# A change to a kernel

A Trainium2 kernel in Tile for eight cores. Each change is traced through the code before it is run; then its result is given, and at the end why.

## The inputs

The reference program's inputs, by name, type and shape, before any split over the cores:

~~~text
x: bfloat16 [16, 256, 256]
ctx_1024: bfloat16 [16, 120, 256]
g_xattn: bfloat16 [1]
g_ffn: bfloat16 [1]
L0_xattn_pe: bfloat16 [512, 64]
L0_xattn_W_in: bfloat16 [256, 256]
L0_xattn_b_in: bfloat16 [256]
L0_xattn_g_ln: bfloat16 [256]
L0_xattn_beta_ln: bfloat16 [256]
L0_xattn_Wp1: bfloat16 [64, 320]
L0_xattn_bp1: bfloat16 [320]
L0_xattn_Wp2: bfloat16 [320, 256]
L0_xattn_bp2: bfloat16 [256]
L0_xattn_a: bfloat16 [1]
L0_xattn_g1: bfloat16 [256]
L0_xattn_be1: bfloat16 [256]
L0_xattn_W1a: bfloat16 [256, 512]
L0_xattn_b1a: bfloat16 [512]
L0_xattn_W1b: bfloat16 [512, 256]
L0_xattn_b1b: bfloat16 [256]
L0_xattn_g2: bfloat16 [256]
L0_xattn_be2: bfloat16 [256]
L0_xattn_W2a: bfloat16 [256, 512]
L0_xattn_b2a: bfloat16 [512]
L0_xattn_W2b: bfloat16 [512, 256]
L0_xattn_b2b: bfloat16 [256]
L0_ffn_Wm: bfloat16 [256, 256]
L0_ffn_bm: bfloat16 [256]
L0_ffn_expert_emb: bfloat16 [32, 16]
L0_ffn_W1: bfloat16 [16, 32, 128]
L0_ffn_b1: bfloat16 [16, 128]
L0_ffn_W2: bfloat16 [16, 128, 32]
L0_ffn_b2: bfloat16 [16, 32]
L0_ffn_Wo: bfloat16 [256, 256]
L0_ffn_bo: bfloat16 [256]
~~~

## The kernel

This version passes the check below.

~~~python
import ml_dtypes
import numpy as np
import concourse.bass as bass
import concourse.tile as tile
from concourse import mybir
FP = mybir.dt.float32
BF = mybir.dt.bfloat16
ALU = mybir.AluOpType
ACT = mybir.ActivationFunctionType
AX = mybir.AxisListType
EPS = 1e-5
S = 120
U = 182
UH = 91
def input_shard_spec():
    return {
        "x": (None, ("core_a", "core_b", "hbm"), None),
        "ctx_1024": (("core_a", "core_b", "hbm"), None, None),
    }
def _tables():
    i128 = np.eye(128, dtype=np.float32)
    j120 = np.zeros((128, 120), np.float32)
    for s in range(120):
        j120[s, 119 - s] = 1.0
    red = np.tile(np.eye(32, dtype=np.float32), (4, 1))
    band = np.zeros((128, 2, 32), np.float32)
    for u in range(U):
        for l in range(32):
            if 0 <= u - 2 * l < S:
                band[u % UH, u // UH, l] = 1.0
    rmask = np.zeros((128, 4), np.float32)
    for p in range(128):
        rmask[p, p // 32] = 1.0
    mask8 = np.zeros((128, 8), np.float32)
    sel_a = np.zeros((128, 128), np.float32)
    for p in range(128):
        rr, s, e, hg = p // 64, (p // 32) % 2, (p // 2) % 16, p % 2
        mask8[p, s * 4 + 2 * rr + hg] = 1.0
        sel_a[e, p] = 1.0
    sel_b = np.zeros((128, 128), np.float32)
    gmask = np.zeros((128, 2, 4), np.float32)
    for p in range(128):
        sel_b[p // 8, p] = 1.0
        gmask[p, p % 2, (p // 2) % 4] = 1.0
    redt = np.zeros((128, 128), np.float32)
    for d in range(32):
        redt[d, d::32] = 1.0
    parts = dict(I128=i128, J120=j120, RED=red, BAND=band.reshape(128, 64), RM=rmask, M8=mask8,
                 SA=sel_a, SB=sel_b, GM=gmask.reshape(128, 8), REDT=redt)
    offs, o = {}, 0
    for k, v in parts.items():
        offs[k] = (o, v.shape[1])
        o += v.shape[1]
    cst = np.concatenate(list(parts.values()), axis=1).astype(ml_dtypes.bfloat16)
    tt = np.zeros((8, UH, 4), np.float32)
    for r in range(8):
        for u in range(U):
            t = 64 * r - 119 + u
            tt[r, u % UH, u // UH] = max(t, 0)
            tt[r, u % UH, 2 + u // UH] = 0.5 if t >= 0 else 0.0
    return cst, offs, tt
def kernel(tc, ins, outs):
    nc = tc.nc
    out = outs[0]
    I = {k.replace("L0_", ""): v[tuple(slice(None) for _ in v.shape)] for k, v in ins.items()}
    cst_np, offs, tt_np = _tables()
    cst_d = nc.inline_tensor(cst_np, name="cst_tab")
    tt_d = nc.inline_tensor(tt_np, name="t_tab")
    one_d = nc.inline_tensor(np.ones((1, 4096), ml_dtypes.bfloat16), name="one_tab")
    hank_d = nc.dram_tensor("hank", [U, 256], BF)
    gate_a = [nc.dram_tensor(f"gate_a{i}", [128, 256], BF) for i in range(2)]
    gate_b = [nc.dram_tensor(f"gate_b{i}", [128, 256], BF) for i in range(2)]
    pid = nc.partition_id()
    V, A, G_, PE = nc.vector, nc.scalar, nc.gpsimd, nc.tensor
    with (
        tc.sbuf_pool(name="c", bufs=1) as cp,
        tc.sbuf_pool(name="w", bufs=2) as wp,
        tc.psum_pool(name="ps", bufs=1) as pp,
    ):
        ORDERED = {mybir.EngineType.PE, mybir.EngineType.Activation, mybir.EngineType.DVE}
        manual = tc.manual_schedule(engines=ORDERED | {mybir.EngineType.SP, mybir.EngineType.Pool})
        manual.__enter__()
        def big(name, dt=FP, cols=1024):
            return pp.tile([128, cols], dt, name=name, tag="big", bufs=2)
        def sm(name, dt=FP, cols=512, tag="sm"):
            return pp.tile([128, cols], dt, name=name, tag=tag, bufs=2 if tag == "sm" else 1)
        def T(shape, dt, name, **kw):
            return cp.tile(shape, dt, name=name, **kw)
        def W(shape, dt, name, tag=None, **kw):
            return wp.tile(shape, dt, name=name, tag=tag or name, **kw)
        ncst = cst_np.shape[1]
        cst = T([128, ncst], BF, "cst")
        nc.sync.dma_start(out=cst[:], in_=cst_d[:])
        C = {k: cst[:, o : o + n] for k, (o, n) in offs.items()}
        I128, J120, RED = C["I128"], C["J120"], C["RED"]
        BAND = C["BAND"].rearrange("p (a l) -> p a l", a=2)
        pe_sb = T([128, 4, 64], BF, "pe_sb")
        A.dma_start(out=pe_sb[:], in_=I["xattn_pe"].rearrange("(n p) d -> p n d", p=128))
        wp1 = T([65, 320], BF, "wp1")
        G_.dma_start(out=wp1[:64], in_=I["xattn_Wp1"])
        G_.dma_start(out=wp1[64:65], in_=I["xattn_bp1"].unsqueeze(0))
        ctx = T([S, 2, 256], BF, "ctx")
        nc.sync.dma_start(out=ctx[:], in_=I["ctx_1024"].rearrange("b s c -> s b c"))
        w_in = T([128, 2, 256], BF, "w_in")
        A.dma_start(out=w_in[:], in_=I["xattn_W_in"].rearrange("(k p) c -> p k c", p=128))
        rows = T([1, 1536], BF, "rows")
        pos = [0]
        def row(name, n, eng):
            r = rows[:, pos[0] : pos[0] + n]
            pos[0] += n
            eng.dma_start(out=r, in_=I[name].unsqueeze(0))
            return r
        b_in = row("xattn_b_in", 256, A)
        wp2 = T([128, 3, 256], BF, "wp2")
        G_.dma_start(out=wp2[:, 0:2, :], in_=I["xattn_Wp2"][0:256].rearrange("(n p) c -> p n c", p=128))
        a_bc = T([128, 1], BF, "a_bc")
        nc.sync.dma_start(out=a_bc[:], in_=I["xattn_a"].unsqueeze(0).to_broadcast([128, 1]))
        tt = T([UH, 4], FP, "tt")
        nc.sync.dma_start(out=tt[:], in_=tt_d[bass.ds(pid, 1)].squeeze(0))
        nc.sync.dma_start(out=wp2[:64, 2, :], in_=I["xattn_Wp2"][256:320])
        bp2 = row("xattn_bp2", 256, nc.sync)
        x_sb = T([128, 4, 256], BF, "x_sb")
        xv = I["x"].rearrange("b l c -> (b l) c").rearrange("(n p) c -> p n c", p=128)
        G_.dma_start(out=x_sb[:], in_=xv)
        g_bc = T([UH, 256], BF, "g_bc")
        A.dma_start(out=g_bc[:], in_=I["xattn_g_ln"].unsqueeze(0).to_broadcast([UH, 256]))
        def wload(name, k, n, eng):
            t = T([128, k, n], BF, name)
            eng.dma_start(out=t[:], in_=I[name].rearrange("(k p) c -> p k c", p=128))
            return t
        w1a = wload("xattn_W1a", 2, 512, G_)
        cols = T([128, 5, 2], BF, "cols")
        cn = {}
        def col(i, n, eng=nc.sync):
            eng.dma_start(
                out=cols[:, i, :], in_=I[n].rearrange("(k p) -> p k", p=128), allow_slow_non_contiguous=True
            )
            cn[n] = cols[:, i, :]
        bmT = T([32, 8], BF, "bmT")
        G_.dma_start(out=bmT[:], in_=I["ffn_bm"].rearrange("(h d) -> d h", d=32), allow_slow_non_contiguous=True)
        emb = T([32, 16], BF, "emb")
        G_.dma_start(out=emb[:], in_=I["ffn_expert_emb"])
        bn = T([16, 160], BF, "bn")
        G_.dma_start(out=bn[:, 0:128], in_=I["ffn_b1"])
        G_.dma_start(out=bn[:, 128:160], in_=I["ffn_b2"])
        col(4, "ffn_bm", G_)
        col(2, "xattn_g2", G_)
        col(3, "xattn_be2", G_)
        def bcast(name, eng, p=128, n=256):
            t = T([p, n], BF, name + "_bc")
            eng.dma_start(out=t[:], in_=I[name].unsqueeze(0).to_broadcast([p, n]))
            return t
        col(0, "xattn_g1")
        col(1, "xattn_be1")
        b1a = row("xattn_b1a", 512, nc.sync)
        bt4 = T([128, 64], BF, "bt4")
        for ci in range(4):
            nc.sync.dma_start(
                out=bt4[32 * ci : 32 * ci + 32, :],
                in_=I["xattn_beta_ln"][64 * ci : 64 * ci + 64].unsqueeze(0).to_broadcast([32, 64]),
            )
        w1b = wload("xattn_W1b", 4, 256, A)
        b1b_bc = bcast("xattn_b1b", nc.sync)
        b2b_bc = bcast("xattn_b2b", nc.sync)
        gx = bcast("g_xattn", nc.sync, n=1)
        gf = bcast("g_ffn", nc.sync, n=1)
        w2a = wload("xattn_W2a", 2, 512, nc.sync)
        b2a = row("xattn_b2a", 512, nc.sync)
        peT = T([65, 640], BF, "peT")
        V.memset(peT[0:64, 0:128], 0.0)
        V.memset(peT[64:65, :], 1.0)
        ones = T([128, 256], BF, "ones")
        V.memset(ones[:], 1.0)
        twos = T([1, 128], BF, "twos")
        V.memset(twos[:], 2.0)
        mhalf = T([128, 4], FP, "mhalf")
        V.memset(mhalf[:], -0.5)
        zmine = T([128, 512], BF, "zmine")
        V.memset(zmine[96:128, :], 0.0)
        def rstd(dst, var, n, p=128, mul=1.0, eps=EPS, tag=""):
            t = W([128, 4], FP, f"ve{tag}")
            V.tensor_scalar(out=t[:p, :n], in0=var, scalar1=mul, scalar2=eps, op0=ALU.mult, op1=ALU.add)
            G_.tensor_tensor(out=dst, in0=t[:p, :n], in1=mhalf[:p, :n], op=ALU.pow)
        def stats(src_of, n, p=128, tag=""):
            st = W([128, 4, 6], FP, f"st{tag}")
            mv = W([128, 4, 2], FP, f"mv{tag}")
            for t in range(n):
                V.bn_stats(out=st[:p, t, :], in_=src_of(t))
            for t in range(n):
                V.bn_aggr(out=mv[:p, t, :], in_=st[:p, t, :])
            return mv
        fbf = {n: T([128, 512], BF, n + "bf") for n in ("f1", "f2")}
        for t in fbf.values():
            G_.memset(t[:], 0.0)
        def fold(w, g, be, b, name, tag="sm"):
            wf = T([128, 2, 512], BF, name + "f")
            bp = sm(name + "bp", tag=tag)
            for k in range(2):
                V.tensor_scalar(out=wf[:, k, :], in0=w[:, k, :], scalar1=g[:, k : k + 1], scalar2=None, op0=ALU.mult)
                PE.matmul(bp[:1, :], lhsT=be[:, k : k + 1], rhs=w[:, k, :], start=(k == 0), stop=False)
            PE.matmul(bp[:1, :], lhsT=ones[0:1, 0:1], rhs=b, start=False, stop=True)
            bf = fbf[name]
            A.copy(out=bf[0:1, :], in_=bp[:1, :])
            return wf, bf
        pt = sm("pt", BF)
        for n in range(4):
            PE.transpose(out=pt[:64, 128 * n : 128 * n + 128], in_=pe_sb[:, n, :], identity=I128)
        V.tensor_copy(out=peT[0:64, 128:640], in_=pt[:64, 0:512])
        ctxT = T([128, 2, 2, S], BF, "ctxT")
        tp = sm("tp", BF, 480)
        tpv = tp[:].rearrange("p (b k s) -> p b k s", b=2, k=2)
        for b in range(2):
            for k in range(2):
                PE.transpose(out=tpv[:, b, k, :], in_=ctx[:, b, 128 * k : 128 * k + 128], identity=J120[:S, :])
        A.copy(out=ctxT[:], in_=tpv)
        stx = T([128, 4, 6], FP, "stx")
        mvx = T([128, 4, 2], FP, "mvx")
        hv = big("hv")
        hT = W([128, 3, U], BF, "hT", tag="h10", bufs=1)
        hth = W([128, 3, U], BF, "hth", tag="h11", bufs=1)
        hvs = [hv[:, 0:U], hv[:, 256 : 256 + U], hv[:, 512 : 512 + U]]
        for m in range(3):
            mm = 128 if m < 2 else 64
            PE.matmul(
                hvs[m][:mm], lhsT=wp1[:, 128 * m : 128 * m + mm], rhs=peT[:, bass.ds(pid * 64 + 9, U)],
                start=True, stop=True,
            )
        for m in range(3):
            mm = 128 if m < 2 else 64
            A.activation(out=hth[:mm, m, :], in_=hvs[m][:mm], func=ACT.Tanh, scale=0.5)
            V.scalar_tensor_tensor(
                out=hT[:mm, m, :], in0=hth[:mm, m, :], scalar=1.0, in1=hvs[m][:mm], op0=ALU.add, op1=ALU.mult
            )
            for t in ((0,), (1,), (2, 3))[m]:
                V.bn_stats(out=stx[:, t, :], in_=x_sb[:, t, :])
        for t in range(4):
            V.bn_aggr(out=mvx[:, t, :], in_=stx[:, t, :])
        ea = T([128, 1], FP, "ea")
        A.activation(out=ea[:], in_=a_bc[:], func=ACT.Exp)
        win = T([UH, 2], FP, "win")
        V.tensor_scalar(out=win[:], in0=tt[:, 0:2], scalar1=ea[:UH], scalar2=-1.0, op0=ALU.mult, op1=ALU.mult)
        A.activation(out=win[:], in_=win[:], func=ACT.Exp)
        V.tensor_tensor(out=win[:], in0=win[:], in1=tt[:, 2:4], op=ALU.mult)
        zp = sm("zp")
        zv = zp[:S].rearrange("p (b c) -> p b c", b=2)
        for b in range(2):
            for k in range(2):
                PE.matmul(zv[:, b, :], lhsT=ctxT[:, b, k, :], rhs=w_in[:, k, :], start=(k == 0), stop=False)
            PE.matmul(zv[:, b, :], lhsT=ones[0:1, :S], rhs=b_in, start=False, stop=True)
        x1 = T([128, 4, 256], FP, "x1")
        xr = x1
        xc = T([128, 4, 256], BF, "xc")
        rs1 = T([128, 4], FP, "rs1")
        rs2 = T([128, 4], FP, "rs2")
        rstd(rs2[:], mvx[:, :, 1], 4, mul=1.0 + EPS, eps=EPS * EPS)
        mvz = stats(lambda b: zv[:, b, :], 2, p=S)
        rsz = W([128, 4], FP, "rs")
        rstd(rsz[:S, :2], mvz[:S, :2, 1], 2, p=S)
        rstd(rs1[:], mvx[:, :, 1], 4)
        wh = W([UH, 2, 256], BF, "wh", tag="xT0", bufs=1)
        whg = W([UH, 2, 256], BF, "whg", tag="xT1", bufs=1)
        hp2 = sm("hp2")
        for a in range(2):
            o = hp2[:UH, 256 * a : 256 * a + 256]
            for m in range(3):
                mm = 128 if m < 2 else 64
                PE.matmul(o, lhsT=hT[:mm, m, UH * a : UH * a + UH], rhs=wp2[:mm, m, :], start=(m == 0), stop=False)
            PE.matmul(o, lhsT=twos[:, :UH], rhs=bp2, start=False, stop=True)
        for a in range(2):
            o = hp2[:UH, 256 * a : 256 * a + 256]
            V.scalar_tensor_tensor(
                out=whg[:, a, :], in0=o, scalar=win[:, a : a + 1], in1=g_bc[:], op0=ALU.mult, op1=ALU.mult
            )
            nc.sync.dma_start(out=hank_d[UH * a : UH * a + UH, :], in_=whg[:, a, :])
        for b in range(2):
            V.tensor_scalar(
                out=zmine[:S, 256 * b : 256 * b + 256], in0=zv[:, b, :], scalar1=mvz[:S, b, 0:1],
                scalar2=rsz[:S, b : b + 1], op0=ALU.subtract, op1=ALU.mult,
            )
        for a in range(2):
            A.activation(
                out=wh[:, a, :], in_=hp2[:UH, 256 * a : 256 * a + 256], func=ACT.Copy, scale=win[:, a : a + 1]
            )
        w1af, b1af = fold(w1a, cn["xattn_g1"], cn["xattn_be1"], b1a, "f1")
        zn = T([128, 8, 512], BF, "zn", tag="mk", bufs=5)
        with tc.collective(replica_groups=[list(range(8))], shared_outs=[zn[:]], sems=1) as cc:
            (recv,) = cc.sems
            cc.remote_dma_broadcast_einops(zn[:], zmine[:], remote_sem=recv, repeat="R p f -> S p R f")
            cc.wait_inc(recv, 16, acquire=[zn[:]])
        znv = zn[:].rearrange("p r (j c) -> p (r j) c", j=2)
        hk = T([S, 32, 256], BF, "hk", tag="A", bufs=1)
        for q in range(2):
            nc.sync.dma_start(
                out=hk[:, 16 * q : 16 * q + 16, :],
                in_=bass.AP(hank_d, 32 * q * 256, [[256, S], [512, 16], [1, 256]]),
            )
        hb = sm("hb", FP, 64)
        for ci in range(4):
            for a in range(2):
                PE.matmul(
                    hb[32 * ci : 32 * ci + 32, :], lhsT=BAND[:UH, a, :], rhs=wh[:, a, 64 * ci : 64 * ci + 64],
                    start=(a == 0), stop=(a == 1),
                )
        Hb = T([128, 64], FP, "Hb")
        w2b = wload("xattn_W2b", 4, 256, nc.sync)
        wm = wload("ffn_Wm", 2, 256, nc.sync)
        W1r = T([64, 16, 128], BF, "W1r")
        for r in range(2):
            nc.sync.dma_start(out=W1r[32 * r : 32 * r + 32], in_=I["ffn_W1"].rearrange("e d i -> d e i"))
        W2r = T([128, 4, 4, 32], BF, "W2r")
        for ej in range(4):
            nc.sync.dma_start(out=W2r[:, :, ej, :], in_=I["ffn_W2"][4 * ej : 4 * ej + 4].rearrange("e i d -> i e d"))
        W1s = T([128, 4, 128], BF, "W1s")
        for ej in range(4):
            nc.sync.dma_start(
                out=W1s[32 * ej : 32 * ej + 32], in_=I["ffn_W1"][4 * ej : 4 * ej + 4].rearrange("e d i -> d e i")
            )
        wo = wload("ffn_Wo", 2, 256, nc.sync)
        bo_bc = bcast("ffn_bo", nc.sync)
        def flip(src, dstT, n, tag="sm"):
            tp = sm("ft", BF, 256 * n, tag)
            tv = tp[:].rearrange("p (k t) -> p k t", k=2)
            for t in range(n):
                for k in range(2):
                    PE.transpose(
                        out=tv[:, k, 128 * t : 128 * t + 128], in_=src[:, t, 128 * k : 128 * k + 128], identity=I128
                    )
            A.copy(out=dstT, in_=tv)
        def hidden_bias(bf, alt=False):
            vs = []
            for p in range(2):
                v = sm("v") if alt else big("v", FP, 512)
                vv = v[:].rearrange("p (m t) -> p m t", m=2)
                for mi in range(2):
                    m = 2 * p + mi
                    PE.matmul(
                        vv[:, mi, :], lhsT=bf[:, 128 * m : 128 * m + 128], rhs=ones[:], start=(mi == 0), stop=False,
                        skip_group_check=True,
                    )
                vs.append(vv)
            return vs
        def hidden_mm(vs, p, xT, wf, tag=""):
            vv = vs[p]
            for mi in range(2):
                m = 2 * p + mi
                for k in range(2):
                    PE.matmul(
                        vv[:, mi, :], lhsT=wf[:, k, 128 * m : 128 * m + 128], rhs=xT[:, k, :], start=False,
                        stop=(k == 1), skip_group_check=True,
                    )
            th = W([128, 2, 256], BF, f"th{tag}")
            A.activation(out=th[:], in_=vv, func=ACT.Tanh, scale=0.5)
            return th
        def hidden_act(vs, p, th, hT_out):
            V.scalar_tensor_tensor(
                out=hT_out[:, 2 * p : 2 * p + 2], in0=th[:], scalar=1.0, in1=vs[p], op0=ALU.add, op1=ALU.mult
            )
        def hidden(vs, xT, wf, hT_out, tag=""):
            for p in range(2):
                hidden_act(vs, p, hidden_mm(vs, p, xT, wf, tag), hT_out)
        def ffn_out(hT_in, w, n=2, tag="sm"):
            o = sm("fo", tag=tag)
            for t in range(n):
                ov = o[:, 256 * t : 256 * t + 256]
                for m in range(4):
                    PE.matmul(
                        ov, lhsT=hT_in[:, m, 128 * t : 128 * t + 128], rhs=w[:, m, :], start=(m == 0), stop=(m == 3)
                    )
            return o[:].rearrange("p (t c) -> p t c", t=2)
        for t in range(4):
            V.tensor_scalar(
                out=xc[:, t, :], in0=x_sb[:, t, :], scalar1=mvx[:, t, 0:1], scalar2=rs2[:, t : t + 1],
                op0=ALU.subtract, op1=ALU.mult,
            )
        xT = [W([128, 2, 256], BF, "xT", tag=f"xT{i}", bufs=1) for i in range(2)]
        h1 = [W([128, 4, 256], BF, "h1", tag=f"h1{i}", bufs=1) for i in range(2)]
        for hf in range(2):
            flip(xc[:, 2 * hf : 2 * hf + 2, :], xT[hf][:], 2)
            if hf == 0:
                V.tensor_tensor(out=Hb[:], in0=hb[:], in1=bt4[:], op=ALU.mult)
                V.tensor_scalar(out=w1b[:], in0=w1b[:], scalar1=0.5, scalar2=None, op0=ALU.mult)
        for hf in range(2):
            hidden(hidden_bias(b1af), xT[hf], w1af, h1[hf], hf)
        tg = T([128, 2], FP, "tg")
        A.activation(out=tg[:, 0:1], in_=gx[:], func=ACT.Tanh)
        A.activation(out=tg[:, 1:2], in_=gf[:], func=ACT.Tanh)
        w2af, b2af = fold(w2a, cn["xattn_g2"], cn["xattn_be2"], b2a, "f2", tag="acc")
        er = sm("er", tag="sf")
        PE.matmul(er[:, 0:16], lhsT=C["REDT"][:32], rhs=emb[:], start=True, stop=True)
        PE.matmul(er[:, 32:40], lhsT=C["REDT"][:32], rhs=bmT[:], start=True, stop=True)
        PE.matmul(er[:, 48:64], lhsT=bn[:, 0:128], rhs=I128[:16, :16], start=True, stop=True)
        PE.matmul(er[:, 64:192], lhsT=C["SA"][:16], rhs=bn[:, 0:128], start=True, stop=True)
        PE.matmul(er[:, 192:224], lhsT=C["SB"][:16], rhs=bn[:, 128:160], start=True, stop=True)
        for t in range(4):
            V.tensor_scalar(
                out=x1[:, t, :], in0=x_sb[:, t, :], scalar1=mvx[:, t, 0:1], scalar2=rs1[:, t : t + 1],
                op0=ALU.subtract, op1=ALU.mult,
            )
        B4 = [128, 4, 256]
        V.tensor_tensor(out=x1[:], in0=x1[:], in1=b1b_bc[:].unsqueeze(1).to_broadcast(B4), op=ALU.add)
        for hf in range(2):
            V.tensor_tensor(
                out=xr[:, 2 * hf : 2 * hf + 2, :], in0=ffn_out(h1[hf], w1b), in1=x1[:, 2 * hf : 2 * hf + 2, :],
                op=ALU.add,
            )
        yp = big("yp")
        ypv = yp[:].rearrange("p (g b) -> p g b", b=16)
        for g in range(64):
            for ci in range(4):
                c = 64 * ci + g
                PE.matmul(
                    ypv[32 * ci : 32 * ci + 32, g, :], lhsT=hk[:, :, c], rhs=znv[:S, :, c], start=True, stop=True
                )
        V.tensor_scalar(out=w2b[:], in0=w2b[:], scalar1=tg[:, 0:1], scalar2=0.5, op0=ALU.mult, op1=ALU.mult)
        b2bf = T([128, 256], FP, "b2bf")
        V.tensor_scalar(out=b2bf[:], in0=b2b_bc[:], scalar1=tg[:, 0:1], scalar2=None, op0=ALU.mult)
        xb = T([128, 4, 256], FP, "xb")
        V.tensor_tensor(out=xb[:], in0=x_sb[:], in1=b2bf[:].unsqueeze(1).to_broadcast(B4), op=ALU.add)
        EB = T([128, 16, 4], BF, "EB")
        V.tensor_tensor(
            out=EB[:], in0=er[:, 0:16].unsqueeze(2).to_broadcast([128, 16, 4]),
            in1=C["RM"].unsqueeze(1).to_broadcast([128, 16, 4]), op=ALU.mult,
        )
        wmr = T([128, 2, 4, 128], BF, "wmr")
        bmc = T([128, 2], FP, "bmc")
        V.tensor_copy(out=bmc[:], in_=cn["ffn_bm"])
        bmr = T([128, 8], FP, "bmr")
        V.tensor_copy(out=bmr[:], in_=er[:, 32:40])
        b1c = T([128, 16], FP, "b1c")
        V.tensor_copy(out=b1c[:], in_=er[:, 48:64])
        B1m = T([128, 8, 128], BF, "B1m")
        V.tensor_tensor(
            out=B1m[:], in0=er[:, 64:192].unsqueeze(1).to_broadcast([128, 8, 128]),
            in1=C["M8"].unsqueeze(2).to_broadcast([128, 8, 128]), op=ALU.mult,
        )
        B2d = T([128, 2, 4, 32], BF, "B2d")
        V.tensor_tensor(
            out=B2d[:].rearrange("p a b d -> p (a b) d"), in0=er[:, 192:224].unsqueeze(1).to_broadcast([128, 8, 32]),
            in1=C["GM"].unsqueeze(2).to_broadcast([128, 8, 32]), op=ALU.mult,
        )
        for i in range(4):
            h = 4 * (i % 2) + 2 + i // 2
            G_.tensor_copy(
                out=wmr[:, :, i, :].rearrange("p k (a d) -> p k a d", a=4),
                in_=wm[:, :, 32 * h : 32 * h + 32].unsqueeze(2).to_broadcast([128, 2, 4, 32]),
            )
        Y = T([128, 16, 64], BF, "Y")
        ypt = yp[:].rearrange("p (g b) -> p b g", b=16)
        for q in range(2):
            V.tensor_tensor(
                out=Y[:, 8 * q : 8 * q + 8, :], in0=ypt[:, 8 * q : 8 * q + 8, :],
                in1=Hb[:].unsqueeze(1).to_broadcast([128, 8, 64]), op=ALU.add,
            )
        wof = T([128, 2, 256], BF, "wof")
        G_.tensor_scalar(out=wof[:], in0=wo[:], scalar1=tg[:, 1:2], scalar2=None, op0=ALU.mult)
        bof = T([128, 256], FP, "bof")
        G_.tensor_scalar(out=bof[:], in0=bo_bc[:], scalar1=tg[:, 1:2], scalar2=None, op0=ALU.mult)
        manual.__exit__(None, None, None)
        manual = tc.manual_schedule(engines=ORDERED | {mybir.EngineType.SP, mybir.EngineType.Pool})
        manual.__enter__()
        Gall = T([128, 2, 4, 2, 512], BF, "Gall", tag="A", bufs=1)
        def front(hf, F):
            tag = ("acc", "sf")[hf]
            dz = sm("dz", tag=tag)
            dzv = dz[:].rearrange("p (t c) -> p t c", t=2)
            for j in range(4):
                for ci in range(4):
                    PE.matmul(
                        dzv[32 * j : 32 * j + 32, :, 64 * ci : 64 * ci + 64],
                        lhsT=I128[:, 32 * ci : 32 * ci + 32],
                        rhs=Y[:].rearrange("p (t j) g -> p t j g", j=4)[:, 2 * hf : 2 * hf + 2, j, :],
                        start=True, stop=True,
                    )
            y = W([128, 2, 256], FP, "y")
            V.tensor_tensor(out=y[:], in0=dzv, in1=xr[:, 2 * hf : 2 * hf + 2, :], op=ALU.mult)
            yield
            mv = stats(lambda t: y[:, t, :], 2, tag=hf)
            rs = W([128, 4], FP, f"rs{hf}")
            rstd(rs[:, :2], mv[:, :2, 1], 2, tag=hf)
            x2 = W([128, 2, 256], FP, "x2")
            vv = hidden_bias(b2af, alt=hf == 1)
            yield
            yn = W([128, 2, 256], BF, "yn", tag=f"yn{hf}", bufs=1)
            for t in range(2):
                V.tensor_scalar(
                    out=yn[:, t, :], in0=y[:, t, :], scalar1=mv[:, t, 0:1], scalar2=rs[:, t : t + 1],
                    op0=ALU.subtract, op1=ALU.mult,
                )
            yT = W([128, 2, 256], BF, "yT", tag=f"xT{hf}", bufs=1)
            flip(yn, yT[:], 2, tag)
            yield
            V.scalar_tensor_tensor(
                out=x2[:], in0=y[:], scalar=tg[:, 0:1], in1=xb[:, 2 * hf : 2 * hf + 2, :], op0=ALU.mult, op1=ALU.add
            )
            h2 = W([128, 4, 256], BF, "h2", tag=f"h1{hf}", bufs=1)
            ths = [hidden_mm(vv, p, yT, w2af, hf) for p in range(2)]
            yield
            for p in range(2):
                hidden_act(vv, p, ths[p], h2)
            yield
            V.tensor_tensor(out=x2[:], in0=ffn_out(h2, w2b, tag=tag), in1=x2[:], op=ALU.add)
            yield
            mv = stats(lambda t: x2[:, t, :], 2, tag=hf)
            rs = W([128, 4], FP, f"rs{hf}")
            rstd(rs[:, :2], mv[:, :2, 1], 2, tag=hf)
            yield
            x3 = W([128, 2, 256], BF, "x3", tag=f"yn{hf}", bufs=1)
            for t in range(2):
                V.tensor_scalar(
                    out=x3[:, t, :], in0=x2[:, t, :], scalar1=mv[:, t, 0:1], scalar2=rs[:, t : t + 1],
                    op0=ALU.subtract, op1=ALU.mult,
                )
            x3T = W([128, 2, 256], BF, "x3T", tag=f"xT{hf}", bufs=1)
            flip(x3, x3T[:], 2, tag)
            yield
            tp = sm("tps", tag=tag)
            tpv = tp[:].rearrange("p (m t) -> p m t", m=2)
            for m in range(2):
                for k in range(2):
                    PE.matmul(
                        tpv[:, m, :], lhsT=wm[:, k, 128 * m : 128 * m + 128], rhs=x3T[:, k, :], start=(k == 0), stop=(k == 1)
                    )
            tT = W([128, 2, 256], BF, "tT")
            for m in range(2):
                A.activation(out=tT[:, m, :], in_=tpv[:, m, :], func=ACT.Identity, bias=bmc[:, m : m + 1])
            F.update(x2=x2, tT=tT)
            lg = sm("lg", FP, 256, tag)
            lgv = lg[:].rearrange("p (t e r m) -> p t e r m", t=2, e=16, r=4)
            for t in range(2):
                for m in range(2):
                    PE.matmul(lgv[:, t, :, :, m], lhsT=tT[:, m, 128 * t : 128 * t + 128], rhs=EB[:], start=True, stop=True)
            yield
            SH = [128, 2, 16, 8]
            def R_(shape, dt, name):
                return W(shape, dt, name, bufs=1)
            def red(dst, src, op):
                V.tensor_reduce(out=dst, in_=src.rearrange("p t e h -> p t h e"), axis=AX.X, op=op)
            def bc(s):
                return s[:].unsqueeze(2).to_broadcast(SH)
            trep = W([128, 2, 512], BF, "trep")
            def repeat(rr):
                tr = sm("tr")
                for hg in range(2):
                    o = tr[:, 256 * hg : 256 * hg + 256]
                    for k in range(2):
                        PE.matmul(o, lhsT=wmr[:, k, 2 * rr + hg, :], rhs=x3T[:, k, :], start=(k == 0), stop=(k == 1))
                return tr
            def repeat_out(rr, tr):
                for hg in range(2):
                    h = 4 * hg + 2 + rr
                    A.activation(
                        out=trep[:, rr, 256 * hg : 256 * hg + 256], in_=tr[:, 256 * hg : 256 * hg + 256],
                        func=ACT.Identity, bias=bmr[:, h : h + 1],
                    )
            F.update(trep=trep)
            lgn = lg[:].rearrange("p (t e h) -> p t e h", t=2, e=16)
            m1 = R_([128, 2, 8], FP, "m1")
            red(m1[:], lgn, ALU.max)
            d = R_(SH, FP, "d")
            V.tensor_tensor(out=d[:], in0=lgn, in1=bc(m1), op=ALU.subtract)
            tr = repeat(0)
            th = R_(SH, FP, "eth")
            A.activation(out=th[:], in_=d[:], func=ACT.Exp)
            o1 = R_(SH, BF, "o1")
            V.tensor_scalar(out=o1[:], in0=d[:], scalar1=0.0, scalar2=None, op0=ALU.is_ge)
            d2 = R_(SH, FP, "d2")
            V.scalar_tensor_tensor(out=d2[:], in0=o1[:], scalar=-1e30, in1=d[:], op0=ALU.mult, op1=ALU.add)
            GA = R_([128, 2, 128], BF, "GA")
            def onehot(s, oh):
                for t in range(2):
                    A.copy(
                        out=GA[:, t].rearrange("p (r s e g) -> p r s e g", r=2, s=2, e=16)[:, :, s],
                        in_=oh[:, t, :, 4:8].rearrange("p e (r g) -> p r e g", r=2),
                    )
            onehot(0, o1)
            yield
            m2 = R_([128, 2, 8], FP, "m2")
            red(m2[:], d2[:], ALU.max)
            o2 = R_(SH, BF, "o2")
            V.tensor_tensor(out=o2[:], in0=d2[:], in1=bc(m2), op=ALU.is_ge)
            e2 = R_([128, 2, 8], FP, "e2")
            F["exp"] = A.activation(out=e2[:], in_=m2[:], func=ACT.Exp)
            yield
            onehot(1, o2)
            z = R_([128, 2, 8], FP, "z")
            red(z[:], th[:], ALU.add)
            wt = R_([128, 2, 2, 2, 4], FP, "wt")
            zv = z[:].rearrange("p t (k r) -> p t k r", k=2)
            V.reciprocal(out=wt[:, :, :, 0].rearrange("p k t r -> p t k r"), in_=zv)
            V.tensor_tensor(
                out=wt[:, :, :, 1].rearrange("p k t r -> p t k r"), in0=e2[:].rearrange("p t (k r) -> p t k r", k=2),
                in1=wt[:, :, :, 0].rearrange("p k t r -> p t k r"), op=ALU.mult,
            )
            ga = sm("ga", BF, 256)
            for t in range(2):
                PE.transpose(out=ga[:, 128 * t : 128 * t + 128], in_=GA[:, t], identity=I128)
            yield
            repeat_out(0, tr)
            GTa = W([128, 256], BF, "GTa")
            A.copy(out=GTa[:], in_=ga[:])
            gda, gdb = gate_a[hf], gate_b[hf]
            nc.sync.dma_start(out=gda[:], in_=GTa[:])
            Gb = Gall[:, hf]
            GJb = W([128, 2, 2, 512], BF, "GJb")
            mk = []
            def onehots(j):
                mk.append(T([128, 2, 4, 512], BF, "mk", tag="mk", bufs=5))
                nc.sync.dma_start(
                    out=mk[j][:, 0].rearrange("p e t -> p (e t)"),
                    in_=bass.AP(gda, j * 8192, [[2048, 4], [0, 32], [1, 2048]]),
                )
            def rows_of(j):
                nc.sync.dma_start(
                    out=mk[j][:, 1].rearrange("p e t -> p (e t)"),
                    in_=bass.AP(gdb, 64 * 256 + j * 2048, [[0, 128], [1, 2048]]),
                )
            def gates(g):
                nc.sync.dma_start(
                    out=Gb[:, g].rearrange("p r t -> p (r t)"),
                    in_=bass.AP(gdb, g * 1024, [[4096, 4], [0, 32], [1, 1024]]),
                )
            onehots(0)
            F.update(GTa=GTa, mk=mk)
            yield
            GB = R_([128, 2, 128], BF, "GB")
            GC = R_([128, 2, 128], BF, "GC")
            gd1 = d
            gd2 = d2
            for oh, gdx, s in ((o1, gd1, 0), (o2, gd2, 1)):
                for k in range(2):
                    V.tensor_tensor(
                        out=gdx[:, :, :, 4 * k : 4 * k + 4], in0=oh[:, :, :, 4 * k : 4 * k + 4],
                        in1=wt[:, k, :, s].unsqueeze(2).to_broadcast([128, 2, 16, 4]), op=ALU.mult,
                    )
            V.tensor_tensor(
                out=GC[:].rearrange("p t (e h) -> p t e h", e=16), in0=gd1[:], in1=gd2[:], op=ALU.add
            )
            A.copy(
                out=GB[:, :, 0:64].rearrange("p t (e r) -> p t e r", e=16),
                in_=GC[:].rearrange("p t (e h) -> p t e h", e=16)[:, :, :, 0:4],
            )
            gj = R_([128, 2, 4, 2, 4], FP, "gj")
            for s, oh in enumerate((o1, o2)):
                V.tensor_reduce(
                    out=gj[:].rearrange("p t ej s r -> p (t ej) s r")[:, :, s],
                    in_=oh[:].rearrange("p t (ej eg) h -> p (t ej) h eg", ej=4)[:, :, 4:8],
                    axis=AX.X, op=ALU.add,
                )
            with nc.allow_low_precision(reason="sums of zeros and at most one 1"):
                for t in range(2):
                    V.tensor_reduce(
                        out=GB[:, t, 64:96].rearrange("p (a c) -> p a c", a=4),
                        in_=GA[:, t].rearrange("p (a ej c) -> p a c ej", a=4, ej=4), axis=AX.X, op=ALU.add,
                    )
            V.tensor_tensor(
                out=GB[:, :, 96:128].rearrange("p t (ej c) -> p t ej c", ej=4),
                in0=gj[:].rearrange("p t ej s r -> p t ej (s r)"),
                in1=wt[:, 1].rearrange("p t s r -> p t (s r)").unsqueeze(2).to_broadcast([128, 2, 4, 8]), op=ALU.mult,
            )
            yield
            gp = sm("gp", BF, 512, ("acc", "sm")[hf])
            gpv = gp[:].rearrange("p (a t) -> p a t", a=2)
            for t in range(2):
                PE.transpose(out=gpv[:, 0, 128 * t : 128 * t + 128], in_=GB[:, t], identity=I128)
                PE.transpose(out=gpv[:, 1, 128 * t : 128 * t + 128], in_=GC[:, t], identity=I128)
            GTb = W([128, 2, 256], BF, "GTb")
            A.copy(out=GTb[:], in_=gpv)
            G_.dma_start(out=gdb[:], in_=GTb[:, 0, :])
            rows_of(0)
            if hf == 0:
                onehots(1)
            gates(0)
            nc.sync.dma_start(
                out=GJb[:].rearrange("p s r t -> p (s r t)"),
                in_=bass.AP(gdb, 96 * 256, [[2048, 4], [0, 32], [1, 2048]]),
            )
            if hf == 0:
                rows_of(1)
            for g in range(1, 4):
                gates(g)
            for j in range(2 - hf, 4):
                onehots(j)
                rows_of(j)
            G_.tensor_tensor(
                out=x2[:], in0=x2[:], in1=bof[:].unsqueeze(1).to_broadcast([128, 2, 256]), op=ALU.add
            )
            F.update(GTb=GTb, Gb=Gb, GJb=GJb)
            yield
            repeat_out(1, repeat(1))
            yield
        def d1(F, k, first):
            e = 4 * (k % 4) + k // 4
            pre = big("pre")
            for r in range(2):
                PE.matmul(
                    pre[:, 512 * r : 512 * r + 512], lhsT=W1r[32 * r : 32 * r + 32, e, :],
                    rhs=F["tT"][32 * r : 32 * r + 32], start=True, stop=True,
                )
            hm = W([128, 1024], BF, "hm", bufs=HM)
            gelu = A.activation(out=hm[:], in_=pre[:], func=ACT.Gelu, bias=b1c[:, e : e + 1])
            if first:
                tc.add_manual_dep(
                    gelu.ins, first.ins.name,
                    mybir.DependencyInfo(mybir.DependencyClass.NoSync, mybir.DependencyReason.DATA),
                    reason="one activation table load",
                )
            F.setdefault("hm", []).append(hm)
        def d2_eo(F, g, between=None):
            F["M"] = []
            for r in range(2):
                eo = sm("eo")
                for ej in range(4):
                    PE.matmul(
                        eo[32 * ej : 32 * ej + 32, :], lhsT=W2r[:, g, ej, :],
                        rhs=F["hm"][4 * g + ej][:, 512 * r : 512 * r + 512], start=True, stop=True,
                    )
                M = W([128, 512], BF, "M", bufs=3)
                V.tensor_tensor(out=M[:], in0=eo[:], in1=F["Gb"][:, g, r, :], op=ALU.mult)
                F["M"].append(M)
                if between and r == 0:
                    between()
        def d2_red(F, g):
            for r in range(2):
                PE.matmul(
                    F["comb"][32 * r : 32 * r + 32, :], lhsT=RED, rhs=F["M"][r][:], start=False, stop=(g == 3),
                    skip_group_check=True,
                )
        def m1_mask(F, j):
            rr, s = j // 2, j % 2
            F["xm"] = []
            for eg in range(4):
                xm = W([128, 512], BF, "xm", bufs=6)
                eng = G_ if eg == 0 else V
                eng.tensor_tensor(out=xm[:], in0=F["trep"][:, rr, :], in1=F["mk"][j][:, 0, eg, :], op=ALU.mult)
                F["xm"].append(xm)
        def warm(ps, n):
            for _ in range(n):
                PE.matmul(ps[:], lhsT=I128, rhs=cst[:, 0:512], start=True, stop=True, skip_group_check=True)
        def m1_mm(F, j, between=None, idle=0):
            rr, s = j // 2, j % 2
            pre = sm("mpre", tag="sf")
            warm(pre, idle)
            for hg in range(2):
                PE.matmul(
                    pre[:, 256 * hg : 256 * hg + 256], lhsT=B1m[:, 4 * s + 2 * rr + hg, :], rhs=F["GTa"][:],
                    start=(hg == 0), stop=False, skip_group_check=True,
                )
            for i, eg in enumerate((1, 2, 3, 0)):
                PE.matmul(
                    pre[:], lhsT=W1s[:, eg, :], rhs=F["xm"][eg][:], start=False, stop=(i == 3), skip_group_check=True
                )
                if between and i == 1:
                    between()
            hs = W([128, 512], BF, "hs")
            A.activation(out=hs[:], in_=pre[:], func=ACT.Gelu)
            F["hs"] = hs
        def m2_mask(F, j):
            rr, s = j // 2, j % 2
            F["he"] = []
            for eg in range(4):
                he = W([128, 512], BF, "he", bufs=4)
                eng = G_ if eg == 0 else V
                eng.tensor_tensor(out=he[:], in0=F["hs"][:], in1=F["mk"][j][:, 1, eg, :], op=ALU.mult)
                F["he"].append(he)
        def m2_mm(F, j, between=None):
            rr, s = j // 2, j % 2
            eo = sm("meo")
            for i, eg in enumerate((1, 2, 3, 0)):
                PE.matmul(
                    eo[:], lhsT=W2r[:, eg].rearrange("p a d -> p (a d)"), rhs=F["he"][eg][:],
                    start=(i == 0), stop=(i == 3),
                )
                if between and i == 1:
                    between()
            M = W([128, 512], BF, "M", bufs=3)
            V.tensor_tensor(out=M[:], in0=eo[:], in1=F["GJb"][:, s, rr, :], op=ALU.mult)
            F.setdefault("MM", {})[j] = M
        def m2_red(F, j):
            rr, s = j // 2, j % 2
            PE.matmul(
                F["comb"][64 + 32 * rr : 96 + 32 * rr, :], lhsT=RED, rhs=F["MM"][j][:], start=False, stop=(s == 1),
                skip_group_check=True,
            )
        def finish_cb(F):
            cb = W([128, 2, 256], BF, "cb", bufs=1)
            A.copy(out=cb[:], in_=F["comb"][:].rearrange("p (m t) -> p m t", m=2))
            F["cb"] = cb
        def finish_mm(F):
            cb = F["cb"]
            fo = sm("fin")
            for t in range(2):
                ov = fo[:, 256 * t : 256 * t + 256]
                for m in range(2):
                    PE.matmul(ov, lhsT=cb[:, m, 128 * t : 128 * t + 128], rhs=wof[:, m, :], start=(m == 0), stop=(m == 1))
            F["fin"] = fo
        def finish(hf, F):
            fo = F["fin"]
            mine = W([128, 512], BF, "mine", bufs=1)
            V.tensor_tensor(out=mine[:], in0=fo[:], in1=F["x2"][:].rearrange("p t c -> p (t c)"), op=ALU.add)
            ev = [W([128, 8, 256], BF, "ev") for _ in range(2)]
            with tc.collective(replica_groups=[list(range(8))], shared_outs=[e[:] for e in ev], sems=2) as cc:
                for t in range(2):
                    cc.remote_dma_broadcast_einops(
                        ev[t][:], mine[:, 256 * t : 256 * t + 256], remote_sem=cc.sems[t], repeat="R p f -> S p R f"
                    )
                for t in range(2):
                    cc.wait_inc(cc.sems[t], 16, acquire=[ev[t][:]])
            for t in range(2):
                for j in range(4):
                    b = 4 * (2 * hf + t) + j
                    eng = (nc.sync, A)[j % 2] if hf else nc.sync
                    eng.dma_start(out=out[b].rearrange("(r l) c -> l r c", r=8), in_=ev[t][32 * j : 32 * j + 32])
        HM = 11
        F = [{}, {}]
        todo = [(n, k) for n in range(2) for k in range(16)]
        used = [0]
        def next_d1(cnt=1, first=None):
            for _ in range(cnt):
                if todo and "tT" in F[todo[0][0]] and 32 - len(todo) - used[0] < HM:
                    hf, k = todo.pop(0)
                    d1(F[hf], k, first)
        fr = [front(hf, F[hf]) for hf in range(2)]
        order = [0]
        for _ in range(8):
            order += [0, 1]
        order += [0, 1, 0, 0, 0, 0, 0, 1, 1, 1]
        for hf in order:
            next(fr[hf])
        manual.__exit__(None, None, None)
        manual = tc.manual_schedule(engines=ORDERED | {mybir.EngineType.SP})
        manual.__enter__()
        def unit(n):
            return F[n // 4], n % 4
        def start_comb(hf):
            f = F[hf]
            comb = pp.tile([128, 512], FP, name="comb", tag="acc", bufs=1)
            f["comb"] = comb
            for hg in range(2):
                PE.matmul(
                    comb[:, 256 * hg : 256 * hg + 256], lhsT=B2d[:, hg].rearrange("p r d -> p (r d)"),
                    rhs=f["GTb"][:, 1, :], start=(hg == 0), stop=False, skip_group_check=True,
                )
        next_d1(2, F[1]["exp"])
        m1_mask(*unit(0))
        m1_mm(*unit(0), idle=8)
        next(fr[1])
        next_d1(2)
        start_comb(0)
        m2_mask(*unit(0))
        m1_mask(*unit(1))
        next_d1(1)
        d2_eo(*unit(0))
        used[0] += 4
        next(fr[1])
        next_d1(2)
        next(fr[0])
        for n in range(8):
            if n < 7:
                m1_mm(*unit(n + 1))
            if n < 6:
                m1_mask(*unit(n + 2))
            if n == 4:
                finish_cb(F[0])
            else:
                if n > 0:
                    m2_red(*unit(n - 1))
                d2_red(*unit(n))
            next_d1(1)
            m2_mm(*unit(n))
            if n < 7:
                m2_mask(*unit(n + 1))
            next_d1(2)
            if n == 4:
                finish_mm(F[0])
                finish(0, F[0])
                start_comb(1)
                d2_red(*unit(n))
            if n in (0, 2):
                next(fr[1])
            if n < 7:
                d2_eo(*unit(n + 1))
                used[0] += 4
                next_d1(1)
            if n % 4 == 3:
                m2_red(*unit(n))
        finish_cb(F[1])
        finish_mm(F[1])
        finish(1, F[1])
        manual.__exit__(None, None, None)
~~~

## The check

Each version is built for the chip and then run in the instruction-level simulator with its race detector on. The run must end, and the outputs must be finite and agree with the reference within bounds. A version can fail by a data race, a semaphore race, a deadlock, NaN or inf, wrong values, a read of memory that it has not written, or a refusal by the build. The simulator fills memory that was never written with NaN and refuses most reads of bytes that still belong to an earlier tile. Tile gives a tile its slot at its first write; tiles of one tag take their slots in the order in which the code first writes them, while other ready work may be reordered; a deadlock over slots is found when the kernel is built. The race detector takes semaphore waits and drains, with what follows from them, as order. Queue order serves between TensorE's matmuls and transposes, except in the row-tile case below; on another engine it does not order a compute instruction's write after an earlier compute instruction's read, whatever the distance. It also counts as data races, when nothing orders them, two engines on one PSUM bank and 32-partition quadrant, reads included; two matmuls from different row tiles of one tiling mode into one bank and quadrant; and two Pool instructions in which different Q7 cores both read or both write the same 16 partitions, the cores being counted from each operand's start partition. A wait on an engine's compute instruction covers its earlier compute instructions. Most reads of SBUF or PSUM bytes last written under another tensor's name are refused, padding included.

## Change 1, to the kernel above

~~~diff
--- before.py
+++ after.py
@@ -772,8 +772,11 @@
                 )
                 if between and i == 1:
                     between()
+            F["meo"] = eo
+        def m2_out(F, j):
+            rr, s = j // 2, j % 2
             M = W([128, 512], BF, "M", bufs=3)
-            V.tensor_tensor(out=M[:], in0=eo[:], in1=F["GJb"][:, s, rr, :], op=ALU.mult)
+            V.tensor_tensor(out=M[:], in0=F["meo"][:], in1=F["GJb"][:, s, rr, :], op=ALU.mult)
             F.setdefault("MM", {})[j] = M
         def m2_red(F, j):
             rr, s = j // 2, j % 2
@@ -831,10 +834,11 @@
         manual.__enter__()
         def unit(n):
             return F[n // 4], n % 4
-        def start_comb(hf):
+        def start_comb(hf, idle=0):
             f = F[hf]
             comb = pp.tile([128, 512], FP, name="comb", tag="acc", bufs=1)
             f["comb"] = comb
+            warm(comb, idle)
             for hg in range(2):
                 PE.matmul(
                     comb[:, 256 * hg : 256 * hg + 256], lhsT=B2d[:, hg].rearrange("p r d -> p (r d)"),
@@ -843,20 +847,20 @@
         next_d1(2, F[1]["exp"])
         m1_mask(*unit(0))
         m1_mm(*unit(0), idle=8)
+        next_d1(2)
+        m2_mask(*unit(0))
+        start_comb(0, idle=4)
+        next_d1(1)
         next(fr[1])
-        next_d1(2)
-        start_comb(0)
-        m2_mask(*unit(0))
         m1_mask(*unit(1))
-        next_d1(1)
         d2_eo(*unit(0))
         used[0] += 4
-        next(fr[1])
+        next_d1(1)
+        next(fr[0])
         next_d1(2)
-        next(fr[0])
         for n in range(8):
             if n < 7:
-                m1_mm(*unit(n + 1))
+                m1_mm(*unit(n + 1), idle=3 * (n == 0))
             if n < 6:
                 m1_mask(*unit(n + 2))
             if n == 4:
@@ -865,22 +869,22 @@
                 if n > 0:
                     m2_red(*unit(n - 1))
                 d2_red(*unit(n))
-            next_d1(1)
+            next_d1(2)
             m2_mm(*unit(n))
             if n < 7:
                 m2_mask(*unit(n + 1))
-            next_d1(2)
+            m2_out(*unit(n))
             if n == 4:
                 finish_mm(F[0])
                 finish(0, F[0])
                 start_comb(1)
                 d2_red(*unit(n))
-            if n in (0, 2):
+            if n in (0, 1, 3):
                 next(fr[1])
             if n < 7:
                 d2_eo(*unit(n + 1))
                 used[0] += 4
-                next_d1(1)
+                next_d1(2)
             if n % 4 == 3:
                 m2_red(*unit(n))
         finish_cb(F[1])
~~~

### Trace

Step 1. Hunks in order.
- `m2_mm` loses its DVE multiply; the bank goes into `F["meo"]`. A new `m2_out` writes `M` (tag `M`, 3 slots) from `F["meo"]` (tag `sm`, 2 slots) and `GJb`.
- `start_comb` gains `idle`, and `warm(comb, idle)` writes the `acc` bank first.
- The lead-in is reordered: `next(fr[1])` is called once instead of twice, and `m2_mask`, `start_comb(0, idle=4)` and the `next_d1` calls move.
- `m1_mm` at n=0 gets `idle=3`.
- `next_d1(1)` becomes `next_d1(2)` before `m2_mm`; `next_d1(2)` after `m2_mask` becomes `m2_out`.
- `next(fr[1])` goes from n in (0, 2) to (0, 1, 3), and the last `next_d1` becomes 2.

Step 2. Where does each generator stand? `order` has 1+8+6=15 zeros and 8+4=12 ones. `front` has 16 yields: the 12th follows the `ga` transposes, the 13th `onehots(0)`, the 14th the GB/GC work, the 15th the `GTb` DMAs, the 16th `repeat_out(1, ...)`. So fr[0] has one phase left and fr[1] four. The new code calls fr[0] once and fr[1] at lead-in, n=0, n=1 and n=3: phases 13, 14, 15, 16. The totals agree and no StopIteration arises.

Step 3. Is each product of fr[1] emitted before its reader?
- `m1_mask(unit 4)` at n=2 reads `trep[:, 0]` and `mk[0][:, 0]`, from phase 13.
- `m1_mm(unit 4)` at n=3 reads `GTa`, phase 13.
- `m1_mask(unit 5)` at n=3, before that trip's `next`, reads `mk[1]`, appended by `onehots(j)` for j=1..3 in phase 15 at n=1.
- `m2_mask(unit 4)` at n=3 reads `mk[0][:, 1]`, from `rows_of(0)` at n=1.
- `d2_eo(unit 4)` at n=3 reads `Gb`, n=1.
- `m1_mask(unit 6)` at n=4 reads `trep[:, 1]`, phase 16 at n=3.
- `start_comb(1)` at n=4 reads `GTb`, n=1; `m2_out(unit 4)` at n=4 reads `GJb`, n=1.
For half 0, `trep[:, 1]` comes from the lead-in `next(fr[0])`, and its first reader is `m1_mask(unit 2)` at n=0. All are written earlier in code, so Tile sees the dependencies.

Step 4. Do the `hm` counts hold against HM=11? Produced: 2, 4, 5; `d2_eo(0)` reads 0..3, used=4; then 6, 8. n=0: 10, `d2_eo(1)` reads 4..7, used=8, then 12. n=1: 14, reads 8..11, then 16. n=2: 18, reads 12..15, used=16, then 20. n=3: 22, reads half 1's 0..3 (global 16..19), then 24. n=4: 26, then 28; n=5: 30, used=28, then 32. n=6: nothing left; `d2_eo(7)` reads 28..31. The largest produced minus used is 6, so the guard never starves a reader, and every reader's index exists.

Step 5. The `sm` slots at the lead-in: half 1's `tr` (phase 10) and `ga` (phase 12) hold both slots until phase 13's `repeat_out(0, tr)` and `A.copy(out=GTa[:], in_=ga[:])`. Does anything needing `sm` now come before the delayed `next(fr[1])`? `m1_mm` uses `sf`, d1 uses `big`, `start_comb` uses `acc`, and `m2_mask` uses no PSUM. The first `sm` request is `d2_eo(0)`, after it. ACT reaches the two releases after five d1 gelus and `hs(0)`; their matmuls are all earlier on PE. The d1 `big` slots rotate on gelus two back, also earlier on ACT. No cycle arises.

Step 6. The `sm` slots in the loop: `meo` is now read after `m2_mask(n+1)`. That mask waits for `hs(n+1)`, whose `m1_mm` opened the trip, and for `he` slots, which `m2_mm(n)` frees. Neither needs `m2_out(n)`. The two added d1s before `m2_mm` touch only `big` and `hm`. No PE instruction between `m2_mm` and `m2_out` asks for an `sm` slot. Afterwards: n=1 gives `gp` then two `eo`; n=3 gives `tr` then two `eo`; n=4 gives `fin`. `gp` and `tr` are read by ACT, `fin` and `eo` by DVE, each emitted with or straight after its writer. The GB/GC inputs of `gp` are from n=0. Slot order and queue order agree.

Step 7. `he` has 4 slots: could `m2_mask(n+1)` overwrite `F["he"]` too early? `m2_mm(n)` has already been issued with the old handles, and slot reuse waits on its PE reads. One of the four writes is on Pool, which is not in the manual set; Pool depends only on `hs` and `mk`, so it does not wait on `m2_out`. `F["meo"]` is read in the same trip with the same `unit(n)`, so the half boundary does not mix handles.

Step 8. `M` has 3 slots. First-write order is unchanged: two from `d2_eo(n)`, one from `m2_out(n)`, two from `d2_eo(n+1)`. n=0: `d2_red(0)` frees two before `d2_eo(1)`. n=4: two of unit 4 are live, and `m2_red(3)` at the end of n=3 freed the third for `m2_out(4)`; `d2_red(4)` then frees the two for `d2_eo(5)`. n=7: `m2_out(7)` precedes the final `m2_red(7)`.

Step 9. `mk` has 5 slots: zn, then half 0's four, then half 1's `mk[0]` in zn's slot. Phase 15 at n=1 writes `mk[1..3]`, reusing slots after `m2_mask` of units 0, 1 and 2. Unit 2's mask is emitted at n=1 before `next(fr[1])`, so SP waits only on earlier work. Before the change the third waited on later-emitted work; now that wait points backwards.

Step 10. Does `warm(comb, 4)` corrupt accumulation? It writes all 128 partitions × 512 columns with start=True, setting bits. Then hg=0 issues `start=(hg == 0)` over 128 partitions; the Trainium skill's PSUM page says such a matmul clears the bits of the whole bank in the written quadrants, so hg=1 overwrites its columns. No earlier `d2_red` or `m2_red` targets this tile: `d2_red(0)` is at n=0. Operands: `cst` has 748 columns, 0:512 loaded by DMA, bf16 on both sides. All four and both B2d matmuls use the full 128 rows, so no row-tile pairing arises, and matmuls finish in issue order per the TensorE page. The `acc` slot waits on half 0's `GTb` copy, done in the second segment.

Step 11. `idle=3 * (n == 0)` gives 3 or 0. It writes `mpre` before its hg=0 start=True, which again clears the bank. The `sf` reuse waits for `hs(0)`'s Gelu read, attached to the first warm matmul.

Step 12. `m2_out` operands: one PSUM input, one SBUF input, bf16 out to SBUF on DVE; that is legal. The PSUM read waits on the last `m2_mm` matmul, and the next tenant of the bank waits on that read.

Step 13. Weighing: no fault was found. The riskiest new access is the late read of `F["meo"]` with only two `sm` slots. It is closed by `m2_out(*unit(n))` standing before every later `sm` request on PE. The second risk, `warm` on `comb`, is closed by `start=(hg == 0)`. Residual doubt lies in Pool's free ordering. The forecast is a pass.

Verdict before the run: it passes the check (chance of passing: 90 in 100).

### Result

The version passed the check.

## Why change 1 passed

A near version deadlocked:

~~~text
concourse.bass_interp.DeadlockException: Deadlock detected!
Tile eo_1117 (needed by I-1118, InstMatmult from kernel.py::713) is waiting for a slot of tag 'sm' of pool 'ps' (bufs=2); all of that tag's slots are held by ga_1038, tr_1011.
If the tiles on a line above must be live at the same time, raise bufs= for their tag or give some of them another tag.
Core 0, ins I-1119, InstMatmult from kernel.py::713 deadlocked waiting for instruction I-1118, InstMatmult from kernel.py::713 to start in instruction I-1119
Core 0, ins I-1120, InstMatmult from kernel.py::713 deadlocked waiting for instruction I-1119, InstMatmult from kernel.py::713 to start in instruction I-1120
[cut]
~~~

From that version to this one:

~~~diff
--- before.py
+++ after.py
@@ -852,4 +852,5 @@
         start_comb(0, idle=4)
         next_d1(1)
+        next(fr[1])
         m1_mask(*unit(1))
         d2_eo(*unit(0))
@@ -879,5 +880,5 @@
                 start_comb(1)
                 d2_red(*unit(n))
-            if n in (0, 1, 2, 3):
+            if n in (0, 1, 3):
                 next(fr[1])
             if n < 7:
~~~

The easiest place to break was the `sm` tag, which has two slots. When the third segment begins, half 1's `tr` (phase 10) and `ga` (phase 12) still hold both. ACT frees them in phase 13, by `repeat_out(0, tr)` and `A.copy(out=GTa[:], in_=ga[:])`. The first new `sm` tenant is the `eo` of `d2_eo(*unit(0))`. The change moves the first `next(fr[1])` behind `start_comb(0, idle=4)`, but still ahead of `d2_eo`. Before it ACT has only work whose matmuls stand earlier on PE (five `d1` and the first `m1_mm`), so both slots come free.

The near version had no `next(fr[1])` there; phase 13 first ran at n=0. Its message says `eo_1117` waits for tag `sm`, held by `ga_1038, tr_1011`. Likely the cycle closes through ACT: the releases then stand behind gelus whose matmuls are queued on PE behind that `eo`. The message does not print this part.

The deciding rule, that a tile takes a slot only when one is free and the ordered engines keep code order, comes from the Tile rules stated under The check, the `manual_schedule` lines and the message. The second hunk drops n=2, keeping four remaining calls for phases 13 to 16; a fifth would exhaust the generator (not run).

On a chip. No chip run of this version is shown, and a pass in the simulator leaves that open.

The trace in hindsight. The forecast was right. Step 5 decided it: it names `tr` and `ga` as holders of both slots and finds `next(fr[1])` before the first `sm` request; the near version's message names the same two tiles. The counts hold on recount: 15 and 12 entries in `order`, 16 yields, a largest `hm` excess of 6, and 748 columns in `cst`.

Step 7 has one false statement: "Pool depends only on `hs` and `mk`". That multiply also needs an `he` slot, one of four, freed by the PE reads in `m2_mm`. The conclusion stands, since those reads are issued earlier. Step 6 miscounts when it speaks of two added d1s before `m2_mm`: `next_d1(1)` became `next_d1(2)`, so only one is added there; its conclusion stands, since a `d1` takes only `big` and `hm` slots. The pass settles in the simulator the doubt over Pool's order that step 13 left open. Step 13 ranks `F["meo"]` as the top risk; the near version broke at step 5's place.

To carry over. When a change moves the call that emits the reads freeing a two-slot PSUM tag, check that those reads still precede the tag's next tenant in code, and that nothing ahead of them on their engine needs a matmul queued behind that tenant.
